# A change to a kernel

A Trainium2 kernel in raw Bass. Each change is traced through the code before it is run; then its result is given, and at the end why.

## The inputs

From the reference program:

~~~python
kernel_name = 'mk_gnn_resnorm_d4_gnn_r32_8f9b25'
~~~

The reference program's inputs, by name, type and shape:

~~~text
x: float32 [50000, 128]
src: int32 [25000]
dst: int32 [25000]
edge_attr_16: float32 [25000, 16]
L0_gnn_W_neigh: float32 [256, 128]
L0_gnn_b_neigh: float32 [128]
L1_gnn_W1: float32 [128, 128]
L1_gnn_W2: float32 [128, 128]
L2_gnn_Wl: float32 [512, 128]
L2_gnn_bl: float32 [512]
L2_gnn_Wr: float32 [512, 128]
L2_gnn_br: float32 [512]
L2_gnn_We: float32 [512, 16]
L2_gnn_att: float32 [4, 128]
L2_gnn_conv_bias: float32 [128]
L2_gnn_g1: float32 [128]
L2_gnn_beta1: float32 [128]
L2_gnn_W1: float32 [256, 128]
L2_gnn_b1: float32 [256]
L2_gnn_W2: float32 [128, 256]
L2_gnn_b2: float32 [128]
L2_gnn_g2: float32 [128]
L2_gnn_beta2: float32 [128]
L3_gnn_W1: float32 [128, 128]
L3_gnn_att_src1: float32 [2, 64]
L3_gnn_att_dst1: float32 [2, 64]
L3_gnn_b1: float32 [128]
L3_gnn_Wsk1: float32 [128, 128]
L3_gnn_bsk1: float32 [128]
L3_gnn_W2: float32 [128, 128]
L3_gnn_att_src2: float32 [2, 64]
L3_gnn_att_dst2: float32 [2, 64]
L3_gnn_b2: float32 [128]
L3_gnn_Wsk2: float32 [128, 128]
L3_gnn_bsk2: float32 [128]
~~~

## The kernel

This version passes the check below. Parts that the changes do not touch are left out, as marked.

~~~python
from contextlib import ExitStack
import numpy as np
import concourse.bass as bass
from concourse import mybir
F32, I32, F16, BF16, U16 = mybir.dt.float32, mybir.dt.int32, mybir.dt.float16, mybir.dt.bfloat16, mybir.dt.uint16
ALU, ACT, AX = mybir.AluOpType, mybir.ActivationFunctionType, mybir.AxisListType
P = 128
D = 128
NODES, EDGES = 50000, 25000
GB = 4
BLOCK = P * GB
SLOT = 6
# ... lines 13 to 15 left out
TURN = GC * SLOTS
J = TURN * -(-EDGES // (P * TURN))
EPAD = P * J
TURNS = J // TURN
ROW = D + 4
HEADS, HD = 4, 4 * D
ATT_IN = 16
# ... lines 23 to 31 left out
RING, HOTS = 8, 3
BANK_BIT, ROW_BITS, HALF_WORDS = 28, 15, 4
STEPB = 6
WORDS = STEPB + 2
STEPS = -(-(TILES + J - 1) // (HOTS * STEPB)) * HOTS * STEPB
# ... lines 37 to 41 left out
OUT_STEPS = 85
# ... lines 43 to 47 left out
class Phase:
# ... lines 49 to 58 left out
    def sb(self, name, shape, dt=F32):
        return self.stack.enter_context(self.nc.sbuf_tensor(f"{self.name}_{name}", shape, dt))
    def ps(self, name, shape, dt=F32):
        return self.stack.enter_context(self.nc.psum_tensor(f"{self.name}_{name}", shape, dt))
# ... lines 63 to 75 left out
def slot_sems(ph, name, slots=SLOT):
# ... lines 77 to 81 left out
def order_sem(ph, name, per_turn=1):
# ... lines 83 to 88 left out
def done(engine, sems, turn, s, per_turn=1):
    if sems.order:
        engine.wait_ge(sems[s], (turn * SLOT + s + 1) * per_turn + sems.base)
        return
    engine.wait_ge(sems[s], (turn + 1) * per_turn + sems.base)
def free(engine, sems, turn, s, per_turn=1):
# ... lines 95 to 100 left out
def bank_free(engine, sems, turn, s, per_turn=1, banks=1):
    n = (turn * SLOT + s + 1 - banks if sems.order else turn + (s - banks) // SLOT + 1) * per_turn + sems.base
    if not isinstance(n, int) or n > 0:
        engine.wait_ge(sems[(s - banks) % SLOT], n)
def pass_on(sp, sems, to):
    with sp.Fori(0, TURNS) as turn:
        for s in range(SLOTS):
            done(sp, sems, turn, s, 16 * GC)
            sp.sem_inc(to[s], 1)
class Keep:
    pass
def constants(nc, keep, stack):
    def sb(name, shape, dt=F32):
        return stack.enter_context(nc.sbuf_tensor(name, shape, dt))
# ... lines 115 to 319 left out
def edge_tables(nc, keep, name, rows, words, stack, full, att_stack):
    e = Edges()
    def sb(n, shape, dt=F32):
        return stack.enter_context(nc.sbuf_tensor(f"{name}_{n}", shape, dt))
# ... lines 324 to 328 left out
    if full:
# ... lines 330 to 338 left out
        e.att = att_stack.enter_context(nc.sbuf_tensor(f"{name}_att", [P, J, ATT_IN], F32))
    with Phase(nc, name + "t") as ph:
        pay, key = ph.sb("pay", [P, J, words]), ph.sb("key", [P, J])
        after, before = ph.sb("after", [P, 1]), ph.sb("before", [P, 1])
        tmp, end = ph.sb("tmp", [P, J]), ph.sb("end", [P, J])
# ... lines 344 to 453 left out
        self.engine, self.sem, self.first, self.n = engine, sem, first, 0
# ... lines 455 to 470 left out
def attention_sum(nc, keep, name, e, agg, rows, weight, tail):
    groups = J // GC
    with Phase(nc, name) as ph:
# ... lines 474 to 478 left out
        with nc.Block() as block:
# ... lines 480 to 496 left out
            def _(dve):
                dve.memset(fixed[:, :], 0.0).then_inc(cleared, 1)
                dve.tensor_copy(rows[:, :, D:ROW], tail[:, :, :].rearrange("p w j -> p j w")).then_inc(tailed, 1)
# ... lines 500 to 582 left out
def walk_tables(nc, keep, name, rows, words, stack, kept=None, krel_rows=None):
# ... lines 584 to 587 left out
    def sb(n, shape, dt=F32):
        return stack.enter_context(nc.sbuf_tensor(f"{name}_{n}", shape, dt))
    e.other_i, e.krel = sb("other_i", [P, J], I32), sb("krel", [P, STEPS])
    e.table, e.close = sb("table", [1, BATCHES, WORDS], I32), sb("close", [1, TILES], U16)
    with Phase(nc, name + "w") as ph:
# ... lines 593 to 610 left out
        with nc.Block() as block:
# ... lines 612 to 620 left out
            def _(act):
                act.wait_ge(turned, 1)
                act.activation(e.other_i[:, :].rearrange("p (q h) -> p h q", h=2), other_ps[:, :, 0:EQ], ACT.Copy)
                if krel_rows is not None:
# ... lines 625 to 628 left out
                    for b, (_, n) in enumerate(STEP_BLOCKS):
                        act.activation(krel_b[0:n, b, :], krel_ps[0:n, b, :], ACT.Copy).then_inc(krel_copied, 1)
# ... lines 631 to 703 left out
def walk(nc, keep, name, e, rows, table, summed, out, start):
    width, fetched = out.shape[1], table.shape[1]
    with Phase(nc, name) as ph:
        hot = ph.sb("hot", [P, HOTS, STEPB, TILE])
        ev = ph.sb("ev", [P, EV, 2, width])
        bank = ph.ps("bank", [P, RING * 512])
# ... lines 710 to 714 left out
        with nc.Block() as block:
# ... lines 716 to 740 left out
            def _(pe):
# ... lines 742 to 746 left out
                with pe.Fori(0, BATCHES // HOTS) as turn:
                    for s in range(HOTS):
# ... lines 749 to 758 left out
                        for k in range(STEPB):
                            row = nc.s_assert_within(word[k] % (1 << ROW_BITS), 0, (J - 1) * ROW, skip_runtime_bounds_check_because=why)
                            to = nc.s_assert_within(word[k] >> (BANK_BIT - 9), 0, (RING - 1) * 512, skip_runtime_bounds_check_because=why)
# ... lines 762 to 840 left out
class FromScaledRows(FromRows):
    def begin(self, act, turn, k, bank, last):
        self.loaded_own(act, turn, k, last)
        for h in range(2):
            ins = act.activation(bank[:, h, :], self.fed[:, k % FED, h, 0:D], ACT.Copy, scale=self.fed[:, k % FED, h, D + 1:D + 2])
        return ins
    def take(self, act, k, to, bank):
        return act.activation(to, bank, ACT.Copy)
class PrepareGatv2:
# ... lines 850 to 852 left out
    def start(self, block, ph, msg, cleared, written):
        xg, alpha_s = ph.sb("xg", [P, 2, GC, P]), ph.sb("alpha_s", [P, 2, GC])
        self.xl_ps = [ph.ps(f"xl_ps{q}", [P, HD]) for q in range(GC)]
# ... lines 856 to 858 left out
        def _(act):
            def copy(turn, c):
                if c % GC == 0:
                    s = c // GC
                    after(act, self.xl_ready, turn, c, GC + 1, TURN)
                    act.activation(xg[:, s % 2].rearrange("p k n -> p (k n)"),
                                   self.xt[:, bass.ds((turn * TURN + c) * P, GC * P)], ACT.Copy).then_inc(copied, 1)
                    after(act, self.first_head, turn, c, GC + 1, TURN)
                    act.activation(alpha_s[:, s % 2, :], self.alpha[:, 0, bass.ds(turn * TURN + c, GC)], ACT.Copy)\
                        .then_inc(staged, 1)
            def head(turn, c):
# ... lines 870 to 874 left out
                act.activation(msg[:, s, k, 0:D], self.xl_ps[k][:, 0:D], ACT.Copy, scale=alpha_s[:, s % 2, k:k + 1])\
# ... lines 876 to 911 left out
GAT_HEADS, GAT_D = 2, D // 2
# ... lines 913 to 918 left out
        self.engine, self.sem, self.first, self.per_turn, self.n = engine, sem, turn * per_turn, per_turn, 0
# ... lines 920 to 925 left out
BANKS, YBANKS = 2, 3
# ... lines 927 to 938 left out
        ins = dve.bn_stats(stats[:, g, :], r[:, g, :])
# ... lines 940 to 944 left out
        ins = dve.bn_aggr(mv[:, g, :], stats[:, g, :])
# ... lines 946 to 962 left out
        ins = act.activation(out[:, g, 0:D], r[:, g, :], ACT.Identity, bias=shift[:, g:g + 1], scale=rstd[:, g:g + 1])
# ... lines 964 to 966 left out
        ins = dve.tensor_scalar(out[:, g, 0:D], r[:, g, :], mv[:, g, 0:1], rstd[:, g:g + 1], ALU.subtract, ALU.mult)
# ... lines 968 to 979 left out
    for turn in range(first):
# ... lines 981 to 983 left out
    for turn in range(total // per_turn, -(-(total + most) // per_turn)):
        steps(turn, True)
def node_sage(nc, keep, x, agg, w, bias, y1):
    with Phase(nc, "n0", freed="turned added stored y_ready x1_ready sums_ready meaned inverted") as ph:
        wa, wb, b, b_rest = ph.sb("wa", [P, D]), ph.sb("wb", [P, D]), ph.sb("b", [1, D]), ph.sb("b_rest", [1, D])
        bias_part, bias_parts = [ph.sb(f"bias_part{i}", [1, D], BF16) for i in range(3)], ph.sb("bias_parts", [3, GB, D], BF16)
        xs, ag = ph.sb("xs", [P, SLOT, GB, D]), ph.sb("ag", [P, SLOT, GB, ROW])
# ... lines 991 to 994 left out
        o = ph.sb("o", [P, SLOT, GB, ROW])
        xt, at = ph.sb("xt", [P, SLOT, GB, P]), ph.sb("at", [P, SLOT, GB, P])
        stats, mv, rstd = ph.sb("stats", [P, SLOT, GB, 6]), ph.sb("mv", [P, SLOT, GB, 2]), ph.sb("rstd", [P, SLOT, GB])
        xt_ps = [ph.ps(f"xt_ps{q}", [P, GB, P]) for q in range(BANKS)]
        at_ps = [ph.ps(f"at_ps{q}", [P, GB, P]) for q in range(BANKS)]
        y_ps = [ph.ps(f"y_ps{q}", [P, GB, D]) for q in range(YBANKS)]
        w_ready = ph.sem("w_ready")
        chain, parts_split, parts_in = ph.sem("chain"), ph.sem("parts_split"), ph.sem("parts_in")
        weights, added = ph.sem("weights"), slot_sems(ph, "added")
# ... lines 1004 to 1009 left out
        with nc.Block() as block:
            @block.sync
            def _(sp):
                sp.dma_start(wa[:, :], w[0:D, :]).then_inc(weights, 16)
                sp.dma_start(wb[:, :], w[D:2 * D, :]).then_inc(weights, 16)
                sp.dma_start(b[:, :], bias.unsqueeze(0)).then_inc(weights, 16)
# ... lines 1016 to 1052 left out
            def _(pe):
                pe.wait_ge(w_ready, 1)
                pe.wait_ge(parts_in, 16 * 3 * GB)
                def turn_over(turn, s):
                    done(pe, x_in, turn, s, 16)
                    done(pe, meaned, turn, s)
                    bank_free(pe, moved, turn, s, 2, BANKS)
# ... lines 1060 to 1064 left out
                def product(turn, s):
                    done(pe, moved, turn, s, 2)
                    bank_free(pe, x1_ready, turn, s, 1, YBANKS)
# ... lines 1068 to 1075 left out
            def _(act):
                ph.free_slots(act)
                act.wait_ge(cleared, 2)
                def apply(turn, s):
# ... lines 1080 to 1082 left out
                    act.activation(o[:, s, :, D], rq[:, s, 0, :], ACT.Copy)
                    act.activation(o[:, s, :, D + 2], rq[:, s, 0, :], ACT.Copy, scale=81.0).then_inc(inverted[s], 1)
# ... lines 1085 to 1089 left out
                def move(turn, s):
                    done(act, turned, turn, s)
                    free(act, y_ready, turn, s)
                    act.activation(xt[:, s], xt_ps[s % BANKS][:, :, :], ACT.Copy).then_inc(moved[s], 1)
                    act.activation(at[:, s], at_ps[s % BANKS][:, :, :], ACT.Copy).then_inc(moved[s], 1)
# ... lines 1095 to 1098 left out
            def _(dve):
# ... lines 1100 to 1103 left out
                dve.wait_ge(weights, 48)
# ... lines 1105 to 1133 left out
def node_gcn(nc, keep, y1, agg, w, beta, x2):
    with Phase(nc, "n1", freed="xp_ready turned y_ready sums_ready stored out_ready") as ph:
        w1, w2, wm, mix_t = ph.sb("w1", [P, D]), ph.sb("w2", [P, D]), ph.sb("wm", [P, D]), ph.sb("mix_t", [P, D])
        near = ph.sb("near", [P, D])
        ys, ag = ph.sb("ys", [P, SLOT, GB, ROW]), ph.sb("ag", [P, SLOT, GB, D])
# ... lines 1139 to 1142 left out
        t_ps = [ph.ps(f"t_ps{q}", [P, GB, P]) for q in range(BANKS)]
        y_ps = [ph.ps(f"y_ps{q}", [P, GB, D]) for q in range(YBANKS)]
        weights, chain, w_ready, w_turned, w_made = (ph.sem(n) for n in ("weights", "chain", "w_ready", "w_turned", "w_made"))
# ... lines 1146 to 1149 left out
        with nc.Block() as block:
            @block.sync
            def _(sp):
                for to, of in zip((w1, w2), w):
                    sp.dma_start(to[:, :], of).then_inc(weights, 16)
# ... lines 1155 to 1172 left out
            def _(pe):
                pe.wait_ge(w_ready, 1)
                pe.transpose(t_ps[0][:, 0, :], w1[:, :], keep.ident[:, :]).then_inc(w_turned, 1)
# ... lines 1176 to 1178 left out
                def turn_over(turn, s):
                    done(pe, xp_ready, turn, s)
                    bank_free(pe, moved, turn, s, 1, BANKS)
                    for g in range(GB):
                        ins = pe.transpose(t_ps[s % BANKS][:, g, :], xp[:, s, g, :], keep.ident[:, :])
                    ins.then_inc(turned[s], 1)
                def product(turn, s):
                    done(pe, moved, turn, s)
                    bank_free(pe, out_ready, turn, s, 1, YBANKS)
# ... lines 1188 to 1194 left out
            def _(act):
# ... lines 1196 to 1200 left out
                def move(turn, s):
                    done(act, turned, turn, s)
                    free(act, y_ready, turn, s)
                    act.activation(xt[:, s], t_ps[s % BANKS][:, :, :], ACT.Copy).then_inc(moved[s], 1)
# ... lines 1205 to 1211 left out
            def _(dve):
                link = linked(dve, chain)
                dve.wait_ge(weights, 32)
                for i, of in enumerate((w1, w2)):
                    link(dve.tensor_scalar(near[:, :], keep.ident[:, :], 1.0 - beta[i], None, ALU.mult))
                    link(dve.scalar_tensor_tensor(of[:, :], of[:, :], beta[i], near[:, :], ALU.mult, ALU.add))
                dve.sem_inc(w_ready, 1)
                dve.wait_ge(w_turned, 1)
                link(dve.tensor_copy(mix_t[:, :], t_ps[0][:, 0, :]))
# ... lines 1221 to 1255 left out
def gatv2_weights(nc, keep, stack, w):
    g = Keep()
    def sb(name, shape, dt=F32):
        return stack.enter_context(nc.sbuf_tensor(f"gat2_{name}", shape, dt))
    g.wl, g.wr, g.att = sb("wl", [P, HD]), sb("wr", [P, HD]), sb("att", [P, HD])
    g.edge, g.bl_parts = sb("edge", [PARTS_IN, HD], BF16), sb("bl_parts", [3, HD], BF16)
    with Phase(nc, "g2w") as ph:
        both, conv = ph.sb("both", [1, 3, HD]), ph.sb("conv", [1, D])
# ... lines 1264 to 1268 left out
        with nc.Block() as block:
            @block.sync
            def _(sp):
                sp.dma_start(both[0:1, 0, :], w["bl"].unsqueeze(0)).then_inc(loaded, 16)
                sp.dma_start(both[0:1, 1, :], w["br"].unsqueeze(0)).then_inc(loaded, 16)
# ... lines 1274 to 1277 left out
                sp.dma_start(g.att[:, :], w["att"].rearrange("h d -> (h d)").partition_broadcast(P)).then_inc(edge_in, 16)
# ... lines 1279 to 1288 left out
            def _(dve):
                link = linked(dve, chain)
                dve.wait_ge(loaded, 64)
                link(dve.tensor_tensor(both[0:1, 2, :], both[0:1, 0, :], both[0:1, 1, :], ALU.add))
                own = both[0:1, 0, :].rearrange("o (h d) -> o h d", h=HEADS)
                link(dve.tensor_tensor(own, own, conv[:, :].unsqueeze(1).broadcast_to([1, HEADS, D]), ALU.add))
                split_bf16(dve, link, both[0:1, 0, :], both[0:1, 1, :], [p[0:1, :] for p in part])
                split_bf16(dve, link, both[0:1, 2, :], both[0:1, 1, :], [p[0:1, :] for p in bias_part])
# ... lines 1297 to 1299 left out
def gatv2_logits(nc, keep, e, g, x, xt, logits, conv_bias, agg):
    with Phase(nc, "lg", freed="turned") as ph:
# ... lines 1302 to 1309 left out
        tr_ps = [ph.ps(f"tr_ps{q}", [P, 4, P]) for q in range(2)]
        at_ps = [ph.ps(f"at_ps{q}", [P, 1024], BF16) for q in range(2)]
        z_ps = [ph.ps(f"z_ps{q}", [P, HD]) for q in range(2)]
# ... lines 1313 to 1318 left out
        with nc.Block() as block:
# ... lines 1320 to 1329 left out
            def _(pool):
                for g in range(J // GC):
                    free(pool, turned, g // SLOTS, g % SLOTS, GC)
                    for k in range(GC):
                        c = g * GC + k
                        for i, of in enumerate((e.other_i, e.key_i)):
                            pool.indirect_dma_start(out=rows[:, g % SLOTS, k, i, :], out_offset=None, in_=x,
                                                    in_offset=bass.IndirectOffsetOnAxis(ap=of[:, c:c + 1], axis=0))\
# ... lines 1338 to 1360 left out
            def _(act):
                ph.free_slots(act)
                def move(turn, c):
# ... lines 1364 to 1366 left out
                    act.activation(tr[:, q, :, :], tr_ps[q][:, 0:2, :], ACT.Copy)
                    act.activation(xt[:, bass.ds((turn * TURN + c) * P, P)], tr_ps[q][:, 0, :], ACT.Copy).then_inc(moved, 1)
                def low(turn, c):
                    act.wait_ge(z_ready, turn * TURN + c + 1)
                    after(act, scored, turn, c, 2, TURN)
                    act.activation(z[:, c % 2, :], z_ps[c % 2][:, :], ACT.Copy, scale=SLOPE).then_inc(z_low, 1)
                pipeline(act, (0, move), (1, low), per_turn=TURN, total=J)
            @block.vector
            def _(dve):
                ones = len(ATT_PARTS) * ATT_IN
                dve.memset(parts[:, :, :, ones:PARTS_IN], 1.0).then_inc(parts_ready, 1)
                def split(turn, c):
# ... lines 1379 to 1382 left out
                    att = e.att[:, bass.ds(turn * TURN + s * GC, GC), :]
# ... lines 1384 to 1386 left out
                    st(dve.tensor_copy(part(0, 3), att.unsqueeze(2).broadcast_to([P, GC, 3, ATT_IN])))
                    st.wait()
                    st(dve.tensor_tensor(rest[:, q], att, parts[:, q, :, 0:ATT_IN], ALU.subtract))
# ... lines 1390 to 1403 left out
                def score(turn, c):
# ... lines 1405 to 1408 left out
                    for h in range(HEADS):
                        part = slice(h * D, (h + 1) * D)
                        ins = dve.tensor_tensor_reduce(junk[:, q, part], z[:, q, part], g.att[:, part], 1.0, 0.0,
# ... lines 1412 to 1422 left out
        chain, ready, done = ph.sem("chain"), ph.sem("ready"), ph.sem("done")
# ... lines 1424 to 1457 left out
def gat_edges(nc, keep, name, e, on_dst, krel_rows, h, a_nodes, a_edges, agg):
    with ExitStack() as stack:
        def sb(n, shape):
            return stack.enter_context(nc.sbuf_tensor(f"{name}_{n}", shape, F32))
        rows, a_dst = sb("rows", [P, J, ROW]), sb("a_dst", [P, GAT_HEADS, J])
        with Phase(nc, name + "g") as ph:
            nodes = ph.sb("nodes", [EQ, 2, TILE, GAT_HEADS])
            parts, rest = ph.sb("parts", [P, STEPS, 2, 3, GAT_HEADS], BF16), ph.sb("rest", [P, 2, STEPS])
            krel = ph.sb("krel", [P, SLICES_IN, SLICE * P], BF16)
            hot = ph.sb("hot", [P, 2, 2, SLICE * P], BF16)
            found, turned = ph.sb("found", [P, GAT_HEADS, STEPS]), ph.sb("turned", [P, GAT_HEADS, len(STEP_BLOCKS), P])
            ordered = ph.sb("ordered", [EQ, GAT_HEADS, 2, P])
            banks = ph.ps("banks", [P, 8, 512])
# ... lines 1471 to 1476 left out
            with nc.Block() as block:
# ... lines 1478 to 1504 left out
                def _(dve):
                    link = linked(dve, split)
                    dve.wait_ge(node_ready, 1)
                    for half in range(2):
                        of = banks[:, 4 + 2 * half:6 + 2 * half, 0:STEPS]
                        to = [parts[:, :, half, part, :].rearrange("p s a -> p a s") for part in range(3)]
                        link(dve.tensor_copy(to[0], of))
                        link(dve.tensor_tensor(rest[:, :, :], of, to[0], ALU.subtract))
                        link(dve.tensor_copy(to[1], rest[:, :, :]))
                        link(dve.tensor_tensor(rest[:, :, :], rest[:, :, :], to[1], ALU.subtract))
                        link(dve.tensor_copy(to[2], rest[:, :, :]))
# ... lines 1516 to 1525 left out
                    for first in range(0, STEPS, OUT_STEPS):
                        n = min(OUT_STEPS, STEPS - first)
                        of = banks[:, first // OUT_STEPS, 0:n * 6].rearrange("p (s t a) -> p t a s", t=3, a=GAT_HEADS)
                        to = found[:, :, first:first + n]
                        dve.tensor_copy(to, of[:, 0]).then_inc(part_sum, 1)
                        for part in (1, 2):
                            sums += 1
                            dve.wait_ge(part_sum, sums)
                            dve.tensor_tensor(to, to, of[:, part], ALU.add).then_inc(part_sum, 1)
# ... lines 1535 to 1538 left out
                def _(pe):
                    pe.wait_ge(loaded, 16)
                    for half in range(2):
                        for a in range(GAT_HEADS):
# ... lines 1543 to 1558 left out
                    for a in range(GAT_HEADS):
# ... lines 1560 to 1562 left out
                    pe.wait_ge(moved, GAT_HEADS * len(STEP_BLOCKS))
                    for a in range(GAT_HEADS):
# ... lines 1565 to 1571 left out
                def _(act):
                    act.wait_ge(turn_ready, 1)
                    for a in range(GAT_HEADS):
                        for b, (_, n) in enumerate(STEP_BLOCKS):
                            act.activation(turned[0:n, a, b, :], banks[0:n, 5 + a, b * P:(b + 1) * P], ACT.Copy).then_inc(moved, 1)
                    act.wait_ge(summed, 1)
                    act.activation(ordered[:, :, :, :].rearrange("q a h r -> q (a h r)"), banks[0:EQ, 7, :], ACT.Copy).then_inc(in_order, 1)
        logits, weight = sb("logits", [P, GAT_HEADS, J]), sb("weight", [P, GAT_HEADS, J])
        tail = sb("tail", [P, 2 * GAT_HEADS, J])
        def make_logits(dve, link):
            link(dve.tensor_tensor(logits[:, :, :], rows[:, :, D:D + GAT_HEADS].rearrange("p j h -> p h j"), a_dst[:, :, :], ALU.add))
            link(dve.scalar_tensor_tensor(logits[:, :, :], logits[:, :, :], SLOPE, logits[:, :, :], ALU.mult, ALU.max))
        softmax(nc, keep, e, GAT_HEADS, logits[:, :, :], weight[:, :, :], name + "s", make_logits,
                tail[:, 0:GAT_HEADS, :], tail[:, GAT_HEADS:, :])
# ... lines 1586 to 1588 left out
def attention_weights(dve, link, out, w, att_src, att_dst, tmp):
    link(dve.tensor_copy(out[:, 0:D], w))
    for i, att in enumerate((att_src, att_dst)):
        link(dve.tensor_tensor(tmp, w, att, ALU.mult))
        link(dve.tensor_reduce(out[:, D + GAT_HEADS * i:D + GAT_HEADS * (i + 1)],
                               tmp.rearrange("p (h c) -> p h c", h=GAT_HEADS), AX.X, ALU.add))
def node_gatv2(nc, keep, x2, agg, w, gat, x3, h3, a3):
    with Phase(nc, "n2", freed="y_ready h_out h_ready turned3 x3_out turned1 x3_ready residual f_ready") as ph:
        names = ("g1", "beta1", "b2", "g2", "beta2")
        vec = {n: ph.sb(n, [P, D]) for n in names}
        w1, b1, w2 = ph.sb("w1", [P, 2, D]), ph.sb("b1", [P, 2]), ph.sb("w2", [P, 2, D])
        w1g, b1g, column, g1_diag = ph.sb("w1g", [P, 2, D]), ph.sb("b1g", [P, 2]), ph.sb("column", [P, 2]), ph.sb("g1_diag", [P, D])
        wh, att, waug, tmp = ph.sb("wh", [P, D]), ph.sb("att", [P, 2, D]), ph.sb("waug", [P, ROW]), ph.sb("tmp", [P, D])
# ... lines 1602 to 1604 left out
        ho, ao = ph.sb("ho", [P, SLOT, GB, ROW]), ph.sb("ao", [P, SLOT, GB, GAT_HEADS])
# ... lines 1606 to 1608 left out
        t1_ps, t3_ps = (ph.ps(n, [P, GB, P]) for n in ("t1_ps", "t3_ps"))
        y_ps = [ph.ps(f"y_ps{q}", [P, GB, P]) for q in range(BANKS)]
        f_ps, h_ps = [ph.ps(f"f_ps{j}", [P, GB, P]) for j in range(2)], [ph.ps(f"h_ps{j}", [P, 2, ROW]) for j in range(2)]
        bias_part, bias_parts = [ph.sb(f"bias_part{i}", [1, D], BF16) for i in range(3)], ph.sb("bias_parts", [3, GB, D], BF16)
        parts_split, parts_in = ph.sem("parts_split"), ph.sem("parts_in")
        weights, chain, w_ready, folded = ph.sem("weights"), ph.sem("chain"), ph.sem("w_ready"), ph.sem("folded")
# ... lines 1615 to 1617 left out
        gelued, h_kept = order_sem(ph, "gelued", 2), order_sem(ph, "h_kept", 4)
# ... lines 1619 to 1624 left out
        with nc.Block() as block, nc.allow_non_contiguous_dma(reason="the FFN's first bias, a column for each half"):
            @block.sync
            def _(sp):
                for n in names:
                    sp.dma_start(vec[n][:, :], w[n].partition_broadcast(P)).then_inc(weights, 16)
                sp.dma_start(w1[:, :, :], w["W1"].rearrange("d (j f) -> d j f", j=2)).then_inc(weights, 16)
                sp.dma_start(w2[:, :, :], w["W2"].rearrange("(j f) d -> f j d", j=2)).then_inc(weights, 16)
                sp.dma_start(b1[:, :], w["b1"].rearrange("(j f) -> f j", j=2)).then_inc(weights, 16)
                sp.dma_start(wh[:, :], gat["W"]).then_inc(weights, 16)
                for i, n in enumerate(("g1", "beta1")):
                    sp.dma_start(column[:, i:i + 1], w[n].unsqueeze(1)).then_inc(weights, 16)
                for i, n in enumerate(("att_src", "att_dst")):
                    sp.dma_start(att[:, i, :], gat[n].rearrange("h c -> (h c)").partition_broadcast(P)).then_inc(weights, 16)
# ... lines 1638 to 1665 left out
            def _(dve):
                link = linked(dve, chain)
                dve.wait_ge(weights, n_weights)
                attention_weights(dve, link, waug[:, :], wh[:, :], att[:, 0, :], att[:, 1, :], tmp[:, :])
                link(dve.tensor_scalar(w1g[:, :, :], w1[:, :, :], column[:, 0:1], None, ALU.mult))
                link(dve.tensor_scalar(g1_diag[:, :], keep.ident[:, :], column[:, 0:1], None, ALU.mult))
                link(dve.tensor_tensor(vec["beta1"][:, :], vec["beta1"][:, :], vec["b2"][:, :], ALU.add))
                split_bf16(dve, link, vec["beta1"][0:1, :], tmp[0:1, :], [p[:, :] for p in bias_part])
                dve.sem_inc(parts_split, 1)
                dve.wait_ge(folded, 1)
                link(dve.tensor_tensor(b1g[:, :], y_ps[0][:, 0, 0:2], b1[:, :], ALU.add))
# ... lines 1677 to 1682 left out
                def statistics(i, ready, rows):
                    def fn(turn, s):
                        done(dve, ready, turn, s)
                        of = rows(s)
                        for g in range(GB):
                            ins = dve.bn_stats(stats[i][:, s, g, :], of[:, g, :])
# ... lines 1689 to 1698 left out
                def second_norm(turn, s):
                    done(dve, rstd2, turn, s)
                    bank_free(dve, x3_ready, turn, s, 1, 2)
# ... lines 1702 to 1716 left out
            def _(pe):
                pe.wait_ge(weights, n_weights)
# ... lines 1719 to 1723 left out
                def ffn2(turn, s):
                    done(pe, gelued, turn, s, 2)
                    bank_free(pe, normed2, turn, s, 1, BANKS)
# ... lines 1727 to 1735 left out
                def turn3(turn, s):
                    done(pe, x3_ready, turn, s)
                    bank_free(pe, moved3, turn, s)
# ... lines 1739 to 1741 left out
                def product3(turn, s):
                    done(pe, moved3, turn, s)
                    bank_free(pe, h_kept, turn, s, 4)
                    for g in range(GB):
                        ins = pe.matmul(h_ps[g // 2][:, g % 2, :], xt3[:, s % 2, g, :], waug[:, :], start=True, stop=True)
                    ins.then_inc(h_ready[s], 1)
                def turn1(turn, s):
                    done(pe, normed1, turn, s)
                    bank_free(pe, moved1, turn, s)
# ... lines 1751 to 1753 left out
                def ffn1(turn, s):
                    done(pe, moved1, turn, s)
                    bank_free(pe, gelued, turn, s, 2)
# ... lines 1757 to 1761 left out
            def _(act):
                ph.free_slots(act)
                def store_h(turn, s):
                    done(act, h_kept, turn, s, 4)
                    act.dma_start(block_rows(h3, turn, s), ho[:, s]).then_inc(h_out[s], 16)
                    act.dma_start(block_rows(a3, turn, s), ao[:, s]).then_inc(h_out[s], 16)
# ... lines 1768 to 1778 left out
                def move3(turn, s):
                    done(act, turned3, turn, s)
                    bank_free(act, h_ready, turn, s, 1, 2)
                    act.activation(xt3[:, s % 2], t3_ps[:, :, :], ACT.Copy).then_inc(moved3[s], 1)
                def keep_h(turn, s):
                    done(act, h_ready, turn, s)
                    free(act, h_out, turn, s, 32)
                    for j in range(2):
                        act.activation(ao[:, s, 2 * j:2 * j + 2, :], h_ps[j][:, :, D + GAT_HEADS:ROW], ACT.Copy).then_inc(h_kept[s], 1)
                        act.activation(ho[:, s, 2 * j:2 * j + 2, :], h_ps[j][:, :, :], ACT.Copy).then_inc(h_kept[s], 1)
                def move1(turn, s):
                    done(act, turned1, turn, s)
                    free(act, y_ready, turn, s)
                    act.activation(xt1[:, s], t1_ps[:, :, :], ACT.Copy).then_inc(moved1[s], 1)
                def gelu(turn, s):
                    done(act, f_ready, turn, s)
                    bank_free(act, y_ready, turn, s, 1, 2)
# ... lines 1796 to 1802 left out
class Attend:
    FIRST_STEPS, LAST_STEPS = 6, 3
    def __init__(self, ph, hs, ag):
        self.hs, self.ag = hs, ag
        self.own, self.top = ph.sb("own", [P, SLOT, GB, GAT_HEADS]), ph.sb("top", [P, SLOT, GB, GAT_HEADS])
        self.most = ph.sb("most", [P, SLOT, GB, GAT_HEADS])
        self.less, self.exps = ph.sb("less", [P, 2, SLOT, GB, GAT_HEADS]), ph.sb("exps", [P, 2, SLOT, GB, GAT_HEADS])
        self.total, self.share = ph.sb("total", [P, SLOT, GB, GAT_HEADS]), ph.sb("share", [P, 2, SLOT, GB, GAT_HEADS])
# ... lines 1811 to 1819 left out
    def first(self, dve, turn, s):
        if s % 2 == 0:
            return
        a, h, two = self, GAT_HEADS, slice(s - 1, s + 1)
# ... lines 1824 to 1828 left out
        st(dve.tensor_tensor(a.own[:, two], a.hs[:, two, :, D:D + h], a.hs[:, two, :, D + h:ROW], ALU.add))
        st(dve.tensor_scalar(a.top[:, two], a.ag[:, two, :, D + h:ROW], 0.0, -BIG, ALU.is_equal, ALU.mult))
        st.wait()
        st(dve.scalar_tensor_tensor(a.own[:, two], a.own[:, two], SLOPE, a.own[:, two], ALU.mult, ALU.max))
        st(dve.tensor_tensor(a.top[:, two], a.top[:, two], a.ag[:, two, :, D:D + h], ALU.add))
        st.wait()
        st(dve.tensor_tensor(a.most[:, two], a.top[:, two], a.own[:, two], ALU.max))
        st.wait()
        st(dve.tensor_tensor(a.less[:, 0, two], a.top[:, two], a.most[:, two], ALU.subtract))
        dve.tensor_tensor(a.less[:, 1, two], a.own[:, two], a.most[:, two], ALU.subtract).then_inc(a.less_ready[s], 1)
# ... lines 1839 to 1842 left out
        free(act, self.share_ready, turn, s)
        act.activation(self.exps[:, :, s - 1:s + 1], self.less[:, :, s - 1:s + 1], ACT.Exp).then_inc(self.exps_ready[s], 1)
    def last(self, dve, turn, s):
        if s % 2 == 0:
            return
        a, two = self, slice(s - 1, s + 1)
        st = Steps(dve, a.steps[1], turn * (SLOT // 2) + s // 2, a.LAST_STEPS)
        done(dve, a.exps_ready, turn, s)
        st(dve.tensor_tensor(a.total[:, two], a.ag[:, two, :, D + GAT_HEADS:ROW], a.exps[:, 0, two], ALU.mult))
        st.wait()
        st(dve.scalar_tensor_tensor(a.total[:, two], a.total[:, two], 1e-16, a.exps[:, 1, two], ALU.add, ALU.add))
        st.wait()
        for k in (s - 1, s):
            free(dve, a.u_ready, turn, k)
        st(dve.reciprocal(a.total[:, two], a.total[:, two]))
        st.wait()
        for i in range(2):
            ins = dve.tensor_tensor(a.share[:, i, two], a.exps[:, i, two], a.total[:, two], ALU.mult)
        ins.then_inc(a.share_ready[s], 1)
    def weigh(self, engine, turn, s, which):
        a = self
        done(engine, a.share_ready, turn, s | 1)
        rows = (a.ag, a.hs)[which]
        return engine.tensor_tensor(a.u[:, s, which].rearrange("p g (h c) -> p g h c", h=GAT_HEADS),
                                    rows[:, s, :, 0:D].rearrange("p g (h c) -> p g h c", h=GAT_HEADS),
# ... lines 1868 to 1882 stand in the diff
        product_ready, s_ready, h_kept, s_out, h_out = (slot_sems(ph, n) for n in ("product_ready", "s_ready", "h_kept", "s_out", "h_out"))
        n_weights = 16 * 9
# ... lines 1885 to 1892 stand in the diff
                    sp.dma_start(b1[:, i:i + 1], one[n].unsqueeze(1)).then_inc(weights, 16)
                    sp.dma_start(b2[:, i, :], two[n].partition_broadcast(P)).then_inc(weights, 16)
                def load(turn, s, used):
                    sp.wait_ge(turned[s], used)
                    sp.wait_ge(added[s], used)
                    sp.dma_start(xs[:, s], block_rows(x3, turn, s)).then_inc(x_in[s], 16)
                    a.load(sp, turn, s, used, h3, agg)
                every_block(sp, load)
            @block.gpsimd
            def _(pool):
                pool.wait_ge(w_ready, 1)
                def add(turn, s):
                    done(pool, x_in, turn, s, 16)
                    free(pool, s_out, turn, s, 16)
                    pool.tensor_tensor(xb[:, s], xs[:, s], wide(bias2[:, :]), ALU.add).then_inc(added[s], 1)
                def combine(turn, s):
                    done(pool, weighed, turn, s, 2)
                    pool.tensor_tensor(a.u[:, s, 0], a.u[:, s, 0], a.u[:, s, 1], ALU.add).then_inc(a.u_ready[s], 1)
                pipeline(pool, (2, combine), (0, add))
            @block.vector
# ... lines 1913 to 1926 stand in the diff
                        a.weigh(dve, turn, s, i).then_inc(weighed[s], 1)
                pipeline(dve, (0, lambda turn, s: a.first(dve, turn, s)), (1, lambda turn, s: a.last(dve, turn, s)), (2, weigh), (4, total))
            @block.tensor
            def _(pe):
                pe.wait_ge(w_ready, 1)
                def turn_over(turn, s):
                    done(pe, x_in, turn, s, 16)
                    bank_free(pe, moved, turn, s)
                    for g in range(GB):
                        ins = pe.transpose(t_ps[:, g, :], xs[:, s, g, :], keep.ident[:, :])
                    ins.then_inc(turned[s], 1)
                def residual(turn, s):
                    done(pe, moved, turn, s)
                    done(pe, a.u_ready, turn, s)
                    bank_free(pe, relued, turn, s)
                    pe.matmul(r_ps[:, :, :], wsk1[:, :], xt[:, s], start=True, stop=False, skip_group_check=True)
                    for g in range(GB):
                        ins = pe.matmul(r_ps[:, g, :], a.u[:, s, 0, g, :], keep.ident[:, :], start=False, stop=g == GB - 1,
                                        skip_group_check=True)
                    ins.then_inc(r_ready[s], 1)
# ... lines 1947 to 1957 stand in the diff
            def _(act):
                ph.free_slots(act)
                act.wait_ge(w_ready, 1)
# ... lines 1961 to 1975 stand in the diff
                    act.activation(xt[:, s], t_ps[:, :, :], ACT.Copy).then_inc(moved[s], 1)
                def relu(turn, s):
                    done(act, r_ready, turn, s)
                    free(act, product_ready, turn, s)
                    act.activation(ht[:, s], r_ps[:, :, :], ACT.Relu, bias=bias1[:, 0:1]).then_inc(relued[s], 1)
                pipeline(act, (5, store), (0, lambda turn, s: a.exp(act, turn, s)), (4, keep_h), (3, relu), (0, move))
                for s in range(SLOT):
                    done(act, s_out, last_turn(s), s, 16)
                    done(act, h_out, last_turn(s), s, 32)
def node_last(nc, keep, s2, h2, agg, out):
    with Phase(nc, "n4", freed="added share_ready exps_ready u_ready out_ready stored weighed") as ph:
        ss, os = (ph.sb(n, [P, SLOT, GB, D]) for n in ("ss", "os"))
        hs, ag = (ph.sb(n, [P, SLOT, GB, ROW]) for n in ("hs", "ag"))
        a = Attend(ph, hs, ag)
        r_ps = [ph.ps(f"r_ps{q}", [P, GB, D]) for q in range(YBANKS)]
        stats, mv, rstd = ph.sb("stats", [P, SLOT, GB, 6]), ph.sb("mv", [P, SLOT, GB, 2]), ph.sb("rstd", [P, SLOT, GB])
        s_in, added, sums_ready, rstd_ready, out_ready, stored = (
            slot_sems(ph, n) for n in ("s_in", "added", "sums_ready", "rstd_ready", "out_ready", "stored"))
        shift, weighed, dve_steps, pool_steps = ph.sb("shift", [P, SLOT, GB]), slot_sems(ph, "weighed"), ph.sem("dve_steps"), ph.sem("pool_steps")
        with nc.Block() as block:
            @block.sync
            def _(sp):
                def load(turn, s, used):
                    sp.wait_ge(weighed[s], used)
                    a.load(sp, turn, s, used, h2, agg)
# ... lines 2001 to 2014 left out
            def _(pe):
                def add(turn, s):
                    bank_free(pe, out_ready, turn, s, 1, YBANKS)
                    done(pe, s_in, turn, s, 16)
                    pe.matmul(r_ps[s % YBANKS][:, :, :], keep.ident[:, :], ss[:, s], start=True, stop=False, skip_group_check=True)
                    done(pe, weighed, turn, s)
                    pe.matmul(r_ps[s % YBANKS][:, :, :], keep.ident[:, :], a.u[:, s, 0], start=False, stop=False, skip_group_check=True)
                    done(pe, a.u_ready, turn, s)
                    pe.matmul(r_ps[s % YBANKS][:, :, :], keep.ident[:, :], a.u[:, s, 1], start=False, stop=True,
# ... lines 2024 to 2026 left out
            def _(dve):
                def sums(turn, s):
# ... lines 2029 to 2031 left out
                    norm_sums(dve, st, r_ps[s % YBANKS], stats[:, s], mv[:, s], sums_ready[s])
# ... lines 2033 to 2038 left out
            def _(act):
# ... lines 2040 to 2043 left out
                def apply(turn, s):
                    done(act, rstd_ready, turn, s)
                    free(act, stored, turn, s, 16)
                    norm_act(act, r_ps[s % YBANKS], rstd[:, s], shift[:, s], os[:, s]).then_inc(out_ready[s], 1)
# ... lines 2048 to 2050 left out
def find_descents(nc, keep, dst, descents):
    with Phase(nc, "fd") as ph:
        key, after_i = ph.sb("key", [P, J], I32), ph.sb("after_i", [P, 1], I32)
        flags, count = ph.sb("flags", [P, J]), ph.sb("count", [P, 1])
        total_ps = ph.ps("total_ps", [P, 1])
        loaded, chain, counted, summed, preset = (ph.sem(n) for n in ("loaded", "chain", "counted", "summed", "preset"))
        view = dst.rearrange("(p j) -> p j", p=P)
        with nc.Block() as block, nc.allow_non_contiguous_dma(reason="the first edge of each partition"):
# ... lines 2059 to 2088 left out
def gnn(nc, x, src, dst, attr, sage, gcn, gat2, gat, out):
# ... lines 2090 to 2092 left out
    agg_dst, m1 = dram("agg_dst", (NPAD, ROW)), dram("m1", (NPAD, ROW))
    y1, h3, h4 = (dram(n, (NPAD, ROW)) for n in ("y1", "h3", "h4"))
    z2, x2, x3, s4, agg2 = (dram(n, (NPAD, D)) for n in ("z2", "x2", "x3", "s4", "agg2"))
    krel_rows = nc.dram_tensor("krel_rows", (STEPS, P), BF16, kind="Internal").ap()
    a3, a4, a_edges = dram("a3", (NPAD, GAT_HEADS)), dram("a4", (NPAD, GAT_HEADS)), dram("a_edges", (GAT_HEADS, EPAD))
    with ExitStack() as stack:
# ... lines 2099 to 2109 left out
        with ExitStack() as walk_stack:
            on_dst = walk_tables(nc, keep, "d", by_dst[1], WD, walk_stack, stack, krel_rows)
            on_src = walk_tables(nc, keep, "s", by_src, WS, walk_stack)
            with nc.sbuf_tensor("x_rows", [P, J, ROW], F32) as rows:
                walk(nc, keep, "e0", on_dst, rows, x, ROW, agg_dst, FromZero(ROW))
            node_sage(nc, keep, x, agg_dst, sage["W"], sage["b"], y1)
            with nc.sbuf_tensor("y_rows", [P, J, ROW], F32) as rows:
# ... lines 2117 to 2127 left out
def kernel(**inputs):
# ... lines 2129 to 2147 left out
    gat2 = layer("L2_gnn_", ("bl", "br", "att", "conv_bias", "g1", "beta1", "b1", "b2", "g2", "beta2"),
                 transposed=("Wl", "Wr", "We", "W1", "W2"))
    both = layer("L3_gnn_", [f"{n}{i}" for i in (1, 2) for n in ("W", "att_src", "att_dst", "b", "Wsk", "bsk")])
    gat = [{n: both[f"{n}{i}"] for n in ("W", "att_src", "att_dst", "b", "Wsk", "bsk")} for i in (1, 2)]
    out = nc.dram_tensor("out", (NPAD, D), F32, kind="ExternalOutput").ap()
    gnn(nc, x, src, dst, attr, {"W": sage["W_neigh"], "b": sage["b_neigh"]}, gcn, gat2, gat, out)
    r = run_bass_kernel_spmd(nc, [arrays], core_ids=[0])
    return r.results[0]["out"][:NODES]
~~~

## The check

Each version is built for the chip and then run in the instruction-level simulator with its race detector on. The run must end, and the outputs must be finite and agree with the reference within bounds. A version can fail by a data race, a semaphore race, a deadlock, NaN or inf, wrong values, a read of memory that it has not written, or a refusal by the build. The simulator fills memory that was never written with NaN and refuses most reads of bytes that still belong to an earlier tile. The race detector takes semaphore waits and drains, with what follows from them, as order. Queue order serves between TensorE's matmuls and transposes, except in the row-tile case below; on another engine it does not order a compute instruction's write after an earlier compute instruction's read, whatever the distance. It also counts as data races, when nothing orders them, two engines on one PSUM bank and 32-partition quadrant, reads included; two matmuls from different row tiles of one tiling mode into one bank and quadrant; and two Pool instructions in which different Q7 cores both read or both write the same 16 partitions, the cores being counted from each operand's start partition. A wait on an engine's compute instruction covers its earlier compute instructions. Most reads of SBUF or PSUM bytes last written under another tensor's name are refused, padding included.

## Change 1, to the kernel above

~~~diff
--- before.py
+++ after.py
@@ -1868,15 +1868,17 @@
                                     a.share[:, which, s].unsqueeze(3).broadcast_to([P, GB, GAT_HEADS, GAT_D]), ALU.mult)
 def node_gat(nc, keep, x3, h3, agg, one, two, s2, h2, a2):
     with Phase(nc, "n3", freed="h_out product_ready r_ready share_ready exps_ready u_ready s_out turned added") as ph:
-        wsk1, wsk2, wh, att = ph.sb("wsk1", [P, D]), ph.sb("wsk2", [P, D]), ph.sb("wh", [P, D]), ph.sb("att", [P, 2, D])
-        waug, tmp, b1, b2 = ph.sb("waug", [P, ROW]), ph.sb("tmp", [P, D]), ph.sb("b1", [P, 2]), ph.sb("b2", [P, 2, D])
+        wsk1, wh, att = ph.sb("wsk1", [P, D]), ph.sb("wh", [P, D]), ph.sb("att", [P, 2, D])
+        both, tmp, b1, b2 = ph.sb("both", [P, D + ROW]), ph.sb("tmp", [P, D]), ph.sb("b1", [P, 2]), ph.sb("b2", [P, 2, D])
+        wsk2, waug = both[:, 0:D], both[:, D:D + ROW]
         bias1, bias2 = ph.sb("bias1", [P, 1]), ph.sb("bias2", [P, D])
         xs, xb, xt, ht = (ph.sb(n, [P, SLOT, GB, D]) for n in ("xs", "xb", "xt", "ht"))
         hs, ag, ho = (ph.sb(n, [P, SLOT, GB, ROW]) for n in ("hs", "ag", "ho"))
         ao = ph.sb("ao", [P, SLOT, GB, GAT_HEADS])
         a = Attend(ph, hs, ag)
-        t_ps, r_ps, s_ps = (ph.ps(n, [P, GB, P]) for n in ("t_ps", "r_ps", "s_ps"))
-        h_ps = [ph.ps(f"h_ps{j}", [P, 2, ROW]) for j in range(2)]
+        t_ps, r_ps = (ph.ps(n, [P, GB, P]) for n in ("t_ps", "r_ps"))
+        both_ps = ph.ps("both_ps", [P, GB, 512])
+        s_ps, h_ps = both_ps[:, :, 0:D], both_ps[:, :, D:D + ROW]
         weights, chain, w_ready = ph.sem("weights"), ph.sem("chain"), ph.sem("w_ready")
         x_in, added, turned, moved, r_ready, relued = (slot_sems(ph, n) for n in ("x_in", "added", "turned", "moved", "r_ready", "relued"))
         weighed = slot_sems(ph, "weighed")
@@ -1885,8 +1887,8 @@
         with nc.Block() as block, nc.allow_non_contiguous_dma(reason="two biases, a float on each partition"):
             @block.sync
             def _(sp):
-                for to, of in ((wsk1, one["Wsk"]), (wsk2, two["Wsk"]), (wh, two["W"])):
-                    sp.dma_start(to[:, :], of).then_inc(weights, 16)
+                for to, of in ((wsk1[:, :], one["Wsk"]), (wsk2, two["Wsk"]), (wh[:, :], two["W"])):
+                    sp.dma_start(to, of).then_inc(weights, 16)
                 for i, n in enumerate(("att_src", "att_dst")):
                     sp.dma_start(att[:, i, :], two[n].rearrange("h c -> (h c)").partition_broadcast(P)).then_inc(weights, 16)
                 for i, n in enumerate(("b", "bsk")):
@@ -1913,14 +1915,14 @@
             def _(dve):
                 link = linked(dve, chain)
                 dve.wait_ge(weights, n_weights)
-                attention_weights(dve, link, waug[:, :], wh[:, :], att[:, 0, :], att[:, 1, :], tmp[:, :])
+                attention_weights(dve, link, waug, wh[:, :], att[:, 0, :], att[:, 1, :], tmp[:, :])
                 link(dve.tensor_tensor(bias1[:, :], b1[:, 0:1], b1[:, 1:2], ALU.add))
                 link(dve.tensor_tensor(bias2[:, :], b2[:, 0, :], b2[:, 1, :], ALU.add))
                 dve.sem_inc(w_ready, 1)
                 def total(turn, s):
                     done(dve, product_ready, turn, s)
                     done(dve, added, turn, s)
-                    dve.tensor_tensor(xb[:, s], xb[:, s], s_ps[:, :, :], ALU.add).then_inc(s_ready[s], 1)
+                    dve.tensor_tensor(xb[:, s], xb[:, s], s_ps, ALU.add).then_inc(s_ready[s], 1)
                 def weigh(turn, s):
                     free(dve, r_ready, turn, s)
                     for i in range(2):
@@ -1947,11 +1949,9 @@
                 def product(turn, s):
                     done(pe, relued, turn, s)
                     bank_free(pe, s_ready, turn, s)
-                    bank_free(pe, h_kept, turn, s, 4)
+                    bank_free(pe, h_kept, turn, s, 2)
                     for g in range(GB):
-                        pe.matmul(s_ps[:, g, :], ht[:, s, g, :], wsk2[:, :], start=True, stop=True)
-                    for g in range(GB):
-                        ins = pe.matmul(h_ps[g // 2][:, g % 2, :], ht[:, s, g, :], waug[:, :], start=True, stop=True)
+                        ins = pe.matmul(both_ps[:, g, 0:D + ROW], ht[:, s, g, :], both[:, :], start=True, stop=True)
                     ins.then_inc(product_ready[s], 1)
                 pipeline(pe, (4, product), (3, residual), (0, turn_over))
             @block.scalar
@@ -1961,15 +1961,14 @@
                 def store(turn, s):
                     done(act, s_ready, turn, s)
                     act.dma_start(block_rows(s2, turn, s), xb[:, s]).then_inc(s_out[s], 16)
-                    done(act, h_kept, turn, s, 4)
+                    done(act, h_kept, turn, s, 2)
                     act.dma_start(block_rows(h2, turn, s), ho[:, s]).then_inc(h_out[s], 16)
                     act.dma_start(block_rows(a2, turn, s), ao[:, s]).then_inc(h_out[s], 16)
                 def keep_h(turn, s):
                     done(act, product_ready, turn, s)
                     free(act, h_out, turn, s, 32)
-                    for j in range(2):
-                        act.activation(ao[:, s, 2 * j:2 * j + 2, :], h_ps[j][:, :, D + GAT_HEADS:ROW], ACT.Copy).then_inc(h_kept[s], 1)
-                        act.activation(ho[:, s, 2 * j:2 * j + 2, :], h_ps[j][:, :, :], ACT.Copy).then_inc(h_kept[s], 1)
+                    act.activation(ao[:, s], both_ps[:, :, D + D + GAT_HEADS:D + ROW], ACT.Copy).then_inc(h_kept[s], 1)
+                    act.activation(ho[:, s], h_ps, ACT.Copy).then_inc(h_kept[s], 1)
                 def move(turn, s):
                     done(act, turned, turn, s)
                     free(act, r_ready, turn, s)
~~~

### Trace

1. The hunks, in order.
- Hunk 1: SBUF tensors `wsk2` [P, 128] and `waug` [P, 132] become column views of one tensor `both` [P, 260]. PSUM tensors `s_ps` [P, 4, 128] and two `h_ps` [P, 2, 132] are replaced by `both_ps` [P, 4, 512]; `s_ps` is its columns 0:128 and `h_ps` its columns 128:260.
- Hunk 2: the weight DMAs take access patterns; `wsk2` lands in `both[:, 0:128]`. The semaphore is `weights`.
- Hunk 3: `attention_weights` writes the view `waug`; VectorE's `total` reads the view `s_ps`.
- Hunk 4: `product` issues four matmuls of 260 columns instead of eight; the wait on `h_kept` goes from 4 to 2 per turn.
- Hunk 5: `store` waits on `h_kept` with 2 per turn; `keep_h` issues two activations from `both_ps` instead of four.

2. PSUM space and bank map. A bank holds 512 fp32 values. `t_ps` is 4 × 128 = 512 values, one bank; `r_ps` is one bank. `both_ps` is 4 × 512 values, four banks, with group g in a bank of its own. The total is 6 of 8 banks. Before the change it was 5: `t_ps`, `r_ps`, `s_ps` and two `h_ps`, each a separate tensor. Whether `Attend` allocates PSUM in its lines 1811 to 1819 is left out. In the new map, bank g holds the skip product in columns 0:128 and the attention product in columns 128:260.

3. SBUF contents of `both`. Is every column written under that name before TensorE reads `both[:, :]`? The DMA `(wsk2, two["Wsk"])` fills 0:128. `attention_weights` copies `out[:, 0:D]` into 128:256, then reduces into `out[:, 128:130]` and `out[:, 130:132]`, which are columns 256:258 and 258:260. All 260 columns are covered. The size is unchanged: 128 + 132 = 260 values per partition.

4. Order of those writes. VectorE starts with `dve.wait_ge(weights, n_weights)`. The DMA count is 3 + 2 + 2 × 2 = 9, and 9 × 16 matches `n_weights = 16 * 9`. The DMA's columns and VectorE's columns are disjoint. After the linked steps comes `dve.sem_inc(w_ready, 1)`, and TensorE begins with `pe.wait_ge(w_ready, 1)`. The body of `linked` is left out; hunk 3 changes only the address that it writes.

5. The new matmul. `both_ps[:, g, 0:260]` is 260 fp32 columns, 1040 bytes, starting at g × 2048 bytes into the tensor, so each output fits within one bank. The stationary `ht[:, s, g, :]` is [128, 128] and the moving `both[:, :]` is [128, 260], under the limit of 512. Each has `start=True, stop=True`, so nothing accumulates. Columns 0:128 equal the old `ht.T @ wsk2` and 128:260 the old `ht.T @ waug`. Columns 260:512 are never written and never read.

6. Indices in `keep_h`. `D + D + GAT_HEADS` is 258 and `D + ROW` is 260, so `ao[:, s]` [P, 4, 2] takes columns 258:260, the old columns 130:132 of `h_ps` shifted by 128. `ho[:, s]` [P, 4, 132] takes 128:260. Both sources step 512 elements between groups within one tensor row, and the offsets are fp32-aligned. The values match the old ones.

7. Counts on `h_kept`. It comes from `slot_sems`, and `keep_h` now adds 2 to `h_kept[s]` each turn. `done(act, h_kept, turn, s, 2)` waits for (turn + 1) × 2 + base: 2 at turn 0, 4 at turn 1, 2(T + 1) at the last turn T. For `bank_free(pe, h_kept, turn, s, 2)` with one bank, n = (turn + (s − 1) // 6 + 1) × 2 + base.
- turn 0, s 0: (−1) // 6 = −1, so n = base; no earlier block exists.
- turn 0, s 1: n = 2 on `h_kept[0]`, both copies of block 0.
- turn 1, s 0: n = 2 on `h_kept[5]`, both copies of block 5.
- turn 3, s 4: n = 8 on `h_kept[3]`, its fourth turn complete.

All three users agree on 2, so no wait is left unreachable and none passes early. `h_kept` is not in the `freed` list.

8. TensorE's write against the readers. Can `product` of block n + 1 overwrite `both_ps` while block n is read? `bank_free(pe, s_ready, turn, s)` waits for `total` of the previous block, and `bank_free(pe, h_kept, turn, s, 2)` waits for both activations. In the other direction, both readers wait on `product_ready[s]`, attached to the last of the four matmuls. The Trainium skill, TensorE: Matmul & The Clock Gate, states that matmuls complete in program order, so one increment covers all four. These pairs are ordered.

9. The two readers against each other. For block (0, 0), VectorE runs `done(dve, product_ready, turn, s)`, `done(dve, added, turn, s)` and then reads `s_ps`, columns 0:128 of all four banks on all 128 partitions. ScalarE runs `done(act, product_ready, turn, s)`, `free(act, h_out, turn, s, 32)` and then reads columns 258:260 and 128:260 of the same four banks on the same partitions. The Trainium skill, PSUM — Partial Sum Buffer, states that two engines on one bank and quadrant collide, a ScalarE read with a VectorE read included, and even at disjoint columns. The old layout kept `s_ps` and `h_ps` in separate tensors. Does any wait order the two reads now?

10. Waits on the VectorE side. `total` waits on `product_ready`, raised by TensorE, and on `added`, raised by Pool after `x_in` and `free(pool, s_out, ...)`. The `s_out` wait concerns the slot's earlier turn. The other printed stages wait on `exps_ready`, `u_ready`, `share_ready` and `r_ready`. In ScalarE's list `(5, store), (0, exp), (4, keep_h), ...`, `exp` stands before `keep_h`, so an `exps_ready` seen in the same step does not cover that step's `keep_h`. No VectorE line waits on `h_kept`.

11. Waits on the ScalarE side. `keep_h` has lag 4, as have `product` and `total`; `store` has lag 5. In the step that runs `keep_h` for block n, `store` handles block n − 1 and its `done(act, s_ready, turn, s)` covers `total` of block n − 1 only. The wait on `s_ready` for block n arrives one step later, after `keep_h` of block n has been issued. `free(act, h_out, ...)` follows DMAs from the slot's earlier turn. The body of `pipeline` is left out. By the printed lags, both engines are released by the same `product_ready[s]` and neither waits for the other: block 0 already has the unordered pair, and so does every block up to the last.

12. Remaining places. `xb`, `ho` and `ao` keep their guards through `s_out` and `h_out`. The `store` DMAs of `ho` and `ao` wait for the full count of 2 on `h_kept`. No wait went away with the removed matmul loop, and `t_ps` and `r_ps` keep banks of their own.

13. Weighing. Space, operand shapes, written bytes and semaphore counts all close in steps 2 to 8, so the build should accept the kernel and no deadlock is expected. The one fault is in steps 9 to 11: VectorE's read of `s_ps` and ScalarE's reads of `h_ps` share all four banks of `both_ps` with no order between them, on every schedule. The forecast is a data race, a PSUM bank conflict, at the first block of `node_gat`.

Verdict before the run: it fails with a data race (chance of passing: 4 in 100).

### Result

The version failed with a data race.

~~~text
PsumBankConflict: PSUM bank conflict (core 0): DVE READ(n3_both_ps) and the earlier Activation READ(n3_both_ps) both use PSUM bank 2, partitions 0-31, and nothing orders them: the earlier instruction is Activation instruction #5800 and engine DVE is only synchronized with Activation instructions through #5797.
Prior Instruction I-26572 : ACT Activation out=[dt.float32@n3_ho_set:[[3168, 128], [1, 528]]] in=[dt.float32@n3_both_ps_set+128:[[2048, 128], [512, 4], [1, 132]], 0, 1, 0] func=ActivationFunctionType.Copy  update:S[n3_h_kept0]++1
Current Instruction I-25883 : DVE TensorTensor wait:S[n3_added0]>=2 out=[dt.float32@n3_xb_set:[[3072, 128], [1, 512]]] in=[dt.float32@n3_xb_set:[[3072, 128], [1, 512]], dt.float32@n3_both_ps_set:[[2048, 128], [512, 4], [1, 128]]] op=AluOpType.add  update:S[n3_s_ready0]++1
~~~

## Trying a fix

Steps 9 to 11 found this: Activation #5800, `keep_h`'s `n3_ho` copy, and `total`'s read meet in `both_ps` bank 2, partitions 0-31, with DVE synchronized only through #5797. `keep_h` must wait for the same block's `s_ready`; its copies then follow `total`, and the shared layout stays.

~~~diff
--- before.py
+++ after.py
@@ -1967,4 +1967,5 @@
                 def keep_h(turn, s):
                     done(act, product_ready, turn, s)
+                    done(act, s_ready, turn, s)
                     free(act, h_out, turn, s, 32)
                     act.activation(ao[:, s], both_ps[:, :, D + D + GAT_HEADS:D + ROW], ACT.Copy).then_inc(h_kept[s], 1)
~~~

`s_ready[s]` rises once per `total`, so `keep_h` now follows that read; `product`'s existing `h_kept` wait orders the next block. The new risk is a deadlock. In one pipeline step `total` needs products fed by the previous step's `relu` and shares fed by earlier `exp` calls, while `exp` precedes `keep_h`, so no cycle appears. No count or space changes; only the left-out `pipeline` and `Attend` lines leave doubt. Chance of passing: 92 in 100.

The patched version passed the check.

The patched version passed: the added `s_ready` wait removes the conflict with no deadlock, though it was not run on a chip. It cures the fault and keeps the merged matmul, giving up the overlap of `total` and `keep_h` within a block. The retained `product_ready` wait is redundant. The cause says that `keep_h` "must wait" for `s_ready`, but that is one choice: any order between the two reads of a block would keep them apart. The cause says "in `both_ps` bank 2", but the message says "PSUM bank 2", which is not an index into that tensor.

## Why change 1 failed

The rule comes from the check and from the Trainium skill, PSUM — Partial Sum Buffer: two engines on one bank and quadrant collide, read against read and at disjoint columns too. In the passing kernel `s_ps` and the two `h_ps` were separate PSUM tensors, and `s_ps` filled a bank of its own with 512 fp32 values, which kept the reads apart. A chip would be harmed where the reads overlap: that page reports an error status and mostly wrong data for colliding readers (not run).

The trace in hindsight. The forecast of the race was right, and steps 9 to 11 decided it. Step 11 rested on the left-out `pipeline`, step 4 on `linked`, step 7 on `slot_sems`, step 2 on `Attend`'s allocations. The failing run settles that the build accepts the space and the 260-column matmuls; the patched version keeps the `h_kept` count of 2. "At the first block" in step 13 is not shown: the message names slot 0 with `n3_added0` at 2, which is turn 0 if base is 1 and turn 1 if base is 0, and base is left out.

To carry over. When two PSUM outputs are merged into one bank to fuse matmuls, list every access to that bank, reads included, and check that a semaphore wait or a drain, or what follows from them, orders each two accesses by different engines that share a 32-partition quadrant. A shared wait on the producer does not order two readers.
